# A change to a kernel

A Trainium2 kernel in raw Bass. Each change is traced through the code before it is run; then its result is given, and at the end why.

## The kernel

This version passes the check below. Parts that the changes do not touch are left out, as marked.

~~~python
from contextlib import ExitStack
import concourse.bass as bass
from concourse import mybir
F32 = mybir.dt.float32
F32R = mybir.dt.float32r
ALU = mybir.AluOpType
ACT = mybir.ActivationFunctionType
AX = mybir.AxisListType
P = 128
BATCH, SEQ, HID = 4, 256, 512
TOK = BATCH * SEQ
TT = TOK // P
KT = HID // P
NH, HD = 128, 64
NG = 8
GH = NH // NG
CH = P
TAPS = 4
INTER = NH * HD
XT = INTER // NG // P
WPG = 2 + 2 * XT
HALF = 512
HB = HALF // SEQ
STEPS = 2 * XT
UNITS = 4 + STEPS
OUTS = 16
SUMS = STEPS - 2
QUAD = XT // 2
PAIR = SEQ + CH
NE, RANK = 8, 16
LORA = NE * RANK
LN_EPS = 1e-5
RMS_EPS = 1e-5
# ... lines 34 to 37 left out
def place_constants(nc, ctx, m):
    def sb(name, shape, dt=F32):
        return ctx.enter_context(nc.sbuf_tensor(name, shape, dt))
    m.ident = sb("ident", [P, P])
    m.ones = sb("ones", [P, 1])
    m.res = sb("res", [P, TT, HID])
# ... lines 44 to 51 stand in the diff
    m.mv = sb("mv", [P, TT, 2])
    m.bank = [ctx.enter_context(nc.psum_tensor(f"bank{i}", [P, HALF], F32)) for i in range(8)]
class LayerNorm:
    NAMES = ["stats", "mv", "eps", "sqrt", "rstd", "nmr", "xn", "xt", "hhi", "hlo"]
# ... lines 56 to 62 left out
    def variances(self, dve, i):
        nc, m, s = self.nc, self.m, self.s
        first, end = self.batches[i]
# ... lines 66 to 71 left out
    def root(self, act, i):
        act.wait_ge(self.s["eps"], i + 1)
        r = self.rstd[:, slice(*self.batches[i])]
        self.nc.scalar.activation(r, r, ACT.Sqrt).then_inc(self.s["sqrt"], 1)
    def scales(self, dve, i):
        nc, s = self.nc, self.s
        at = slice(*self.batches[i])
# ... lines 79 to 83 left out
    def normalise(self, act, t):
        batch = [first <= t < end for first, end in self.batches].index(True)
        act.wait_ge(self.s["nmr"], batch + 1)
        if t >= 4:
            act.wait_ge(self.s["xt"], t - 3)
        self.nc.scalar.activation(self.xn[:, t % 4, :], self.m.res[:, t, :], ACT.Identity,
                                  scale=self.rstd[:, t:t + 1], bias=self.nmr[:, t:t + 1]).then_inc(self.s["xn"], 1)
    def transpose(self, pe, t):
# ... lines 92 to 94 left out
        for k in range(KT):
            last = self.nc.tensor.transpose(self.m.bank[t % 2][:, k * P:(k + 1) * P],
# ... lines 97 to 109 left out
def three_pass(nc, out, w_hi, w_lo, x_hi, x_lo, first, last):
    nc.tensor.matmul(out, w_hi, x_hi, start=first, stop=False)
    nc.tensor.matmul(out, w_hi, x_lo, start=False, stop=False)
    return nc.tensor.matmul(out, w_lo, x_hi, start=False, stop=last)
def semaphores(nc, ctx, prefix, names):
    return {n: ctx.enter_context(nc.semaphore(f"{prefix}_{n}")) for n in names}
def ffn_phase(nc, m, tag, x_dram, out_dram, base_wt, router_wt, lora_a, lora_b, dt_of=None, ln=None):
    with ExitStack() as ctx:
        def sb(name, shape, dt=F32):
            return ctx.enter_context(nc.sbuf_tensor(f"{tag}_{name}", shape, dt))
# ... lines 120 to 147 left out
        MID_BANK, LT_BANK, WT_BANK = m.bank[2], m.bank[3], m.bank[5]
# ... lines 149 to 409 left out
        def _(pe):
# ... lines 411 to 437 left out
            def transpose_weights(h):
# ... lines 439 to 441 left out
                for t in range(4):
                    last = nc.tensor.transpose(WT_BANK[:, t * P:(t + 1) * P], wide[:, h, t, :], m.ident[:, :])
                last.then_inc(s["wt"], 1)
            def base(t):
# ... lines 446 to 454 left out
                at = slice(t * P, (t + 1) * P)
# ... lines 456 to 458 left out
            def lora_b_products(t):
                h, at = t // 4, slice(t % 4 * P, (t % 4 + 1) * P)
# ... lines 461 to 512 left out
class DtPart:
    def __init__(self, nc, ctx, m, tag, xn, w_dt, dt_bias, ncs_dram, ip):
        def sb(name, shape, dt=F32):
            return ctx.enter_context(nc.sbuf_tensor(f"dt_{name}", shape, dt))
        self.nc, self.m, self.w_dt, self.dt_bias, self.ncs_dram, self.ip = nc, m, w_dt, dt_bias, ncs_dram, ip
# ... lines 518 to 557 left out
    def project(self, pe, h):
        nc, m, s = self.nc, self.m, self.s
        pe.wait_ge(s["w_lo"], 1)
        pe.wait_ge(self.ln.s["hlo"], 4 * h + 4)
        at = slice(h * HALF, (h + 1) * HALF)
        for k in range(KT):
            last = three_pass(nc, m.bank[3 - h][:, :], self.w_hi[:, k, :], self.w_lo[:, k, :],
                              m.h_hi[:, k, at], m.h_lo[:, k, at], k == 0, k == KT - 1)
        last.then_inc(s["dt"], 1)
# ... lines 567 to 589 left out
    def sums_on_dve(self, dve, h):
# ... lines 591 to 599 left out
        for t in range(4):
            at = slice(t * CH, (t + 1) * CH)
# ... lines 602 to 604 left out
        for t in range(4):
            at = slice(t * CH, (t + 1) * CH)
# ... lines 607 to 611 left out
    def transpose_rows(self, pe, h):
        nc, m, s = self.nc, self.m, self.s
        pe.wait_ge(s["cs"], 4 * h + 4)
        for src, bank in ((self.ncs, 4), (self.dt, 6)):
            for t in range(4):
                last = nc.tensor.transpose(m.bank[bank + h][:, t * NH:(t + 1) * NH],
# ... lines 618 to 621 left out
        for i, (dst, bank) in enumerate(((m.ncs, 4), (m.dtt, 6))):
# ... lines 623 to 626 left out
def first(g):
    return isinstance(g, int) and g == 0
# ... lines 629 to 631 left out
    st = u - 4
    return 2 + 2 * (st // 2), st % 2, 2 + st // 2
def w_freed(eng, s, g, w):
# ... lines 635 to 639 left out
    elif p == -2:
        eng.wait_ge(s["proj"], 1 + UNITS * g)
    elif p == -1:
        eng.wait_ge(s["gate"], 1 + STEPS * g)
    elif p < 2:
        eng.wait_ge(s["proj"], 1 + UNITS * g + p + 3)
    elif p % 2 == 0:
        eng.wait_ge(s["proj"], 1 + UNITS * g + 4 + p)
    else:
        eng.wait_ge(s["gate"], 1 + STEPS * g + p - 1)
# ... lines 650 to 655 stand in the diff
            return ctx.enter_context(nc.sbuf_tensor(f"mx_{name}", shape, dt))
        self.nc, self.m, self.w_in, self.conv_w, self.conv_b, self.d_skip = nc, m, w_in, conv_w, conv_b, d_skip
        self.s = semaphores(nc, ctx, "mx", [
            "const_in", "nw_in", "const", "proj", "gate", "xt", "y", "cb", "out", "ss",
            "evac", "th", "tg", "decay", "sq", "yhi", "whi", "wohi", "gcopy", "root",
            "tap", "conv", "mix", "xd", "sg", "ysb", "cbt", "gsum", "outsb", "ms", "inv", "wolo",
# ... lines 662 to 670 left out
        self.cb = sb("cb", [P, 2 + XT])
# ... lines 672 to 685 left out
    def round_w(self, act, g, w):
        act.wait_ge(self.raw_in[w % 3], 16 * (WPG // 3 * g + w // 3 + 1))
        w_freed(act, self.s, g, w)
        self.nc.scalar.activation(self.w_hi[:, w % 3, :, :], self.w_raw[:, w % 3, :, :],
                                  ACT.Copy).then_inc(self.s["whi"], 1)
# ... lines 691 to 694 left out
    def project(self, pe, g, u):
        nc, m, s = self.nc, self.m, self.s
        w, hf, _ = unit_of(u)
        pe.wait_ge(s["wlo"], 1 + WPG * g + w + 1)
        if not (first(g) and u < 2):
            pe.wait_ge(s["tap"], 1 + (TAPS - 1) * (UNITS * g + u - 1))
        at = slice(hf * HALF, (hf + 1) * HALF)
        for k in range(KT):
            last = three_pass(nc, m.bank[u % 2][:, :], self.w_hi[:, w % 3, k, :], self.w_lo[:, w % 3, k, :],
                              m.h_hi[:, k, at], m.h_lo[:, k, at], k == 0, k == KT - 1)
        last.then_inc(s["proj"], 1)
# ... lines 706 to 713 left out
    def evacuate(self, act, g, u):
        s = self.s
        _, _, c = unit_of(u)
        act.wait_ge(s["proj"], 1 + UNITS * g + u + 1)
        if u < 4:
            if not first(g):
                act.wait_ge(s["ysb"], 1 + STEPS * g + u - 3)
        elif u < 8:
            act.wait_ge(s["cb"], 1 + 2 * g + (u - 4) // 2 + 1)
        else:
            act.wait_ge(s["ysb"], 1 + STEPS * g + u - 7)
        self.nc.scalar.activation(self.acc[:, u % 4, :, :],
                                  self.m.bank[u % 2][:, :].rearrange("p (b t) -> p b t", b=HB),
                                  ACT.Identity, bias=self.cb[:, c:c + 1],
                                  scale=self.cw[:, c, TAPS - 1:TAPS]).then_inc(s["evac"], 1)
    def tap(self, dve, g, u, k):
        s = self.s
        _, _, c = unit_of(u)
        if k == 1:
            dve.wait_ge(s["evac"], 1 + UNITS * g + u + 1)
        else:
            dve.wait_ge(s["tap"], 1 + (TAPS - 1) * (UNITS * g + u) + k - 1)
        src = self.m.bank[u % 2][:, :].rearrange("p (b t) -> p b t", b=HB)
        dst = self.acc[:, u % 4, :, k:SEQ]
        self.nc.vector.scalar_tensor_tensor(dst, src[:, :, 0:SEQ - k], self.cw[:, c, TAPS - 1 - k:TAPS - k], dst,
                                            ALU.mult, ALU.add).then_inc(s["tap"], 1)
    def taps(self, dve, g, u):
        for k in range(1, TAPS):
            self.tap(dve, g, u, k)
def mixer_phase(nc, m, ip, norm_w, w_out, ncs_dram, next_ln):
    with ExitStack() as ctx:
        def sb(name, shape, dt=F32):
            return ctx.enter_context(nc.sbuf_tensor(f"mx_{name}", shape, dt))
        s, acc, d_raw, w_hi, w_lo = ip.s, ip.acc, ip.d_raw, ip.w_hi, ip.w_lo
# ... lines 748 to 755 stand in the diff
        gncs = sb("gncs", [P, TT, GH])
        csb = sb("csb", [P, 2, 2, HALF])
        th = sb("th", [P, 2, HALF])
        xd = sb("xd", [P, 2, HB * 2, 2, HD])
# ... lines 760 to 772 stand in the diff
        def loop_groups(eng, group):
# ... lines 774 to 779 stand in the diff
            def load_wo(g, j):
                sp.wait_ge(s["wolo"], 1 + XT * g + max(j - 1, 0))
                sp.dma_start(wo_raw[:, j % 2, :], w_out[g, j, :, :]).then_inc(wo_in[j % 2], 16)
            def load_cs(g, st):
                step_slot_freed(sp, s["decay"], g, st)
                src = ncs_dram[g, st // 2, :, st % 2, :].partition_broadcast(P)
                sp.dma_start(csb[:, st % 2, :, :], src).then_inc(cs_in[st % 2], 16)
            def load_norm_w(g):
                sp.wait_ge(s["wolo"], 1 + XT * g)
                sp.dma_start(nw[:, :], norm_w[g, :, :]).then_inc(s["nw_in"], 16)
# ... lines 790 to 797 left out
            def group(g, more):
                for st in range(STEPS):
# ... lines 800 to 807 left out
                    if st % 2 == 1 and (st + 1) // 2 < XT:
# ... lines 809 to 811 left out
                if more:
                    load_late(g + 1)
# ... lines 814 to 820 stand in the diff
                rows = csb[:, i, :, :].rearrange("p h (b l) -> p (h b) l", b=HB)
                nc.gpsimd.affine_select(out=rows[:, :, 0:CH], in_=rows[:, :, 0:CH], compare_op=ALU.is_ge, fill=MASKED,
                                        base=0, pattern=[[0, 2 * HB], [1, CH]],
                                        channel_multiplier=-1).then_inc(s["masked0"], 1)
                step_slot_freed(pool, s["y"], g, st)
                nc.gpsimd.affine_select(out=mix[:, i, :, :, :].rearrange("p h b l -> p (h b) l")[:, :, SEQ:PAIR],
                                        in_=rows[:, :, CH:SEQ], compare_op=ALU.is_ge, fill=MASKED,
                                        base=0, pattern=[[0, 2 * HB], [1, CH]],
                                        channel_multiplier=-1).then_inc(s["masked1"], 1)
# ... lines 830 to 842 stand in the diff
                pool.wait_ge(s["sq"], 1 + STEPS * g + st + 1)
                if st >= 4:
                    pool.wait_ge(s["ssum"], 1 + SUMS * g + st - 3)
                nc.gpsimd.tensor_tensor(ssum[:, i, :], ssum[:, i, :], sq[:, i, :], ALU.add).then_inc(s["ssum"], 1)
            mask_diagonals(0, 0)
            ip.remainder_w(pool, 0, 3)
            def group(g, more):
                for st in range(STEPS + 1):
                    if st + 1 < STEPS:
                        mask_diagonals(g, st + 1)
                    elif st + 1 == STEPS and more:
                        mask_diagonals(g + 1, 0)
                    if st >= 1:
                        gate_y(g, st - 1)
                    if st + 4 < WPG:
# ... lines 858 to 881 stand in the diff
            def tanh_conv(g, u):
                act.wait_ge(s["tap"], 1 + (TAPS - 1) * (UNITS * g + u + 1))
                act.wait_ge(s["conv"], 1 + UNITS * g + max(u - 1, 0))
                nc.scalar.activation(th[:, u % 2, :], acc[:, u % 4, :, :].rearrange("p b t -> p (b t)"),
                                     ACT.Tanh).then_inc(s["th"], 1)
            def decay_from_first(g, st):
                i, j, hf = st % 2, st // 2, st % 2
                act.wait_ge(s["masked0"], 1 + STEPS * g + st + 1)
# ... lines 890 to 895 left out
            def decay_from_second(g, st):
                i, j, hf = st % 2, st // 2, st % 2
                act.wait_ge(s["masked1"], 1 + STEPS * g + st + 1)
                for b in range(HB):
                    for hd in range(2):
                        tile, head = 2 * (HB * hf + b) + 1, 2 * j + hd
                        last = nc.scalar.activation(mix[:, i, hd, b, SEQ:PAIR], mix[:, i, hd, b, SEQ:PAIR], ACT.Exp,
                                                    bias=gncs[:, tile, head:head + 1], scale=-1.0)
                last.then_inc(s["decay"], 1)
            def tanh_gate(g, st):
# ... lines 906 to 933 stand in the diff
            evacuate(0, 2)
            decay_from_first(0, 0)
            evacuate(0, 3)
            tanh_conv(0, 2)
            decay_from_second(0, 0)
            ip.round_w(act, 0, 3)
# ... lines 940 to 947 stand in the diff
                    if not here and more:
                        act.wait_ge(s["const"], 1 + 5 * (g + 1) + 3)
                    if here or more:
                        decay_from_first(gn, stn)
                    if st + 4 < WPG:
# ... lines 953 to 1009 stand in the diff
                dve.wait_ge(s["th"], 1 + UNITS * g + u + 1)
                a = acc[:, u % 4, :, :].rearrange("p b t -> p (b t)")
                nc.vector.scalar_tensor_tensor(a, th[:, u % 2, :], 1.0, a, ALU.add, ALU.mult).then_inc(s["conv"], 1)
            def keep_bc(g, hf):
                dve.wait_ge(s["cb"], 1 + 2 * g + hf + 1)
                dve.wait_ge(s["mix"], 1 + STEPS * g)
                banks = Y_BANK if hf == 0 else O_BANK
                for b in range(HB):
                    last = nc.vector.tensor_copy(cbt[:, hf, b, :], banks[b][:, 0:PAIR])
                last.then_inc(s["cbt"], 1)
            def make_mix(g, st):
                i, hf = st % 2, st % 2
# ... lines 1022 to 1026 left out
                nc.vector.tensor_tensor(a, a, both, ALU.mult).then_inc(s["mix"], 1)
            def scale_x(g, st):
                i, j, hf = st % 2, st // 2, st % 2
                dve.wait_ge(s["xt"], 1 + STEPS * g + st + 1)
                dve.wait_ge(s["y"], 1 + STEPS * g + max(st - 1, 0))
                nc.vector.tensor_tensor(
                    xd[:, i, :, :, :], T_BANK[:, :].rearrange("p (t h c) -> p t h c", h=2, c=HD),
                    gdt[:, 4 * hf:4 * hf + 4, 2 * j:2 * j + 2].unsqueeze(3).to_broadcast([P, 4, 2, HD]),
                    ALU.mult).then_inc(s["xd"], 1)
# ... lines 1036 to 1045 stand in the diff
                a = sg[:, st % 2, :]
# ... lines 1047 to 1072 stand in the diff
                nc.vector.tensor_copy(gncs[:, :, :], m.ncs[:, :, bass.ds(g * GH, GH)]).then_inc(s["const"], 1)
            def head_constants(g):
                dve.wait_ge(s["xd"], 1 + STEPS * g)
                dve.wait_ge(s["ysb"], 1 + STEPS * g)
                nc.vector.tensor_scalar(dh[:, :], d_raw[:, :], 0.5, None, ALU.mult).then_inc(s["const"], 1)
                nc.vector.tensor_scalar(gdt[:, :, :], m.dtt[:, :, bass.ds(g * GH, GH)], 0.5, None,
                                        ALU.mult).then_inc(s["const"], 1)
# ... lines 1080 to 1082 left out
            silu_conv(0, 0)
            silu_conv(0, 1)
            taps(0, 2)
            taps(0, 3)
            silu_conv(0, 2)
# ... lines 1088 to 1187 stand in the diff
                    nc.tensor.matmul(banks[b][:, 0:SEQ], bb[:, 0:CH], cc, start=True, stop=True)
                    last = nc.tensor.matmul(banks[b][:, SEQ:PAIR], bb[:, CH:SEQ], cc[:, CH:SEQ],
                                            start=True, stop=True)
                last.then_inc(s["cb"], 1)
# ... lines 1192 to 1198 stand in the diff
                                               acc[:, st % 4, t // 2, t % 2 * CH:(t % 2 + 1) * CH], m.ident[:, :])
                last.then_inc(s["xt"], 1)
            def project_gate(g, st):
                w, hf = 3 + 2 * (st // 2), st % 2
                pe.wait_ge(s["wlo"], 1 + WPG * g + w + 1)
                pe.wait_ge(s["sg"], 1 + STEPS * g + st)
                at = slice(hf * HALF, (hf + 1) * HALF)
                for k in range(KT):
                    last = three_pass(nc, G_BANK[:, :], w_hi[:, w % 3, k, :], w_lo[:, w % 3, k, :],
                                      m.h_hi[:, k, at], m.h_lo[:, k, at], k == 0, k == KT - 1)
                last.then_inc(s["gate"], 1)
            def mix_tokens(g, st):
# ... lines 1211 to 1215 left out
                else:
                    pe.wait_ge(s["ysb"], 1 + STEPS * g + st - 1)
                for b in range(HB):
                    c0 = b * SEQ
                    for hd in range(2):
                        rows = slice(hd * HD, (hd + 1) * HD)
                        nc.tensor.matmul(Y_BANK[i][rows, c0:c0 + SEQ], xd[:, i, 2 * b, hd, :],
                                         mix[:, i, hd, b, 0:SEQ], start=True, stop=False)
                    for hd in range(2):
                        rows = slice(hd * HD, (hd + 1) * HD)
# ... lines 1226 to 1247 stand in the diff
                for t in range(4):
                    last = nc.tensor.matmul(T_BANK[:, 4 * hf + t:4 * hf + t + 1], ssum[:, hf, t * P:(t + 1) * P],
                                            m.ones[:, :], start=True, stop=True)
                last.then_inc(s["ss"], 1)
# ... lines 1252 to 1291 stand in the diff
    with ExitStack() as ctx:
        place_constants(nc, ctx, m)
        ip = InProj(nc, ctx, m, w_in, conv_w, conv_b, d_skip)
# ... lines 1295 to 1299 left out
def kernel(**inputs):
# ... lines 1301 to 1304 left out
    tiles = a["attn_in_proj_w"].reshape(-1, P, KT, P).transpose(0, 3, 2, 1)
# ... lines 1306 to 1311 left out
    arrays = {
# ... lines 1313 to 1319 left out
        "norm_w": a["attn_norm_w"].reshape(NG, XT, P).transpose(0, 2, 1),
        "w_out": a["attn_out_proj_w"].T.reshape(NG, XT, P, HID),
        "base_wt": a["ffn_base_W"].T.reshape(KT, P, HID).transpose(1, 0, 2).reshape(P, KT * HID),
        "router_wt": a["ffn_router_W"].T.reshape(KT, P, NE).transpose(1, 0, 2),
        "lora_a": a["ffn_lora_A"].transpose(1, 0, 2).reshape(KT, P, LORA).transpose(1, 0, 2),
# ... lines 1325 to 1331 stand in the diff
    out = nc.dram_tensor("out", (TOK, HID), F32, kind="ExternalOutput").ap()
    program(nc, ncs_dram=ncs_dram, out=out, **aps)
    r = run_bass_kernel_spmd(nc, [{f"in_{k}": v for k, v in arrays.items()}], core_ids=[0])
    return r.results[0]["out"].reshape(BATCH, SEQ, HID)
~~~

## The check

Each version is built for the chip and then run in the instruction-level simulator with its race detector on. The run must end, and the outputs must be finite and agree with the reference within bounds. A version can fail by a data race, a semaphore race, a deadlock, NaN or inf, wrong values, a read of memory that it has not written, or a refusal by the build. The simulator fills memory that was never written with NaN and refuses most reads of bytes that still belong to an earlier tile.

## Change 1, to the kernel above

~~~diff
--- before.py
+++ after.py
@@ -44,8 +44,6 @@
     m.gacc = sb("gacc", [P, TT, HID])
     m.h_hi = sb("h_hi", [P, KT, TOK], F32R)
     m.h_lo = sb("h_lo", [P, KT, TOK], F32R)
-    m.yg_hi = sb("yg_hi", [P, QUAD, 2, HALF], F32R)
-    m.yg_lo = sb("yg_lo", [P, QUAD, 2, HALF], F32R)
     m.ncs = sb("ncs", [P, TT, NH])
     m.dtt = sb("dtt", [P, TT, NH])
     m.stat = sb("stat", [P, TT, 6])
@@ -650,6 +648,9 @@
 def start_at_one(eng, sems):
     for sem in sems:
         eng.sem_inc(sem, 1)
+def start_after_quad(eng, sems):
+    for sem in sems:
+        eng.sem_inc(sem, 1 + XT)
 class InProj:
     def __init__(self, nc, ctx, m, w_in, conv_w, conv_b, d_skip):
         def sb(name, shape, dt=F32):
@@ -748,8 +749,10 @@
         wo_in = [ctx.enter_context(nc.semaphore(f"mx_wo_in{i}")) for i in range(2)]
         cs_in = [ctx.enter_context(nc.semaphore(f"mx_cs_in{i}")) for i in range(2)]
         wo_raw = sb("wo_raw", [P, 2, HID])
-        wo_hi = sb("wo_hi", [P, QUAD, HID], F32R)
-        wo_lo = sb("wo_lo", [P, QUAD, HID], F32R)
+        wo_hi = sb("wo_hi", [P, XT, HID], F32R)
+        wo_lo = sb("wo_lo", [P, XT, HID], F32R)
+        yt_hi = sb("yt_hi", [P, 2, QUAD, P], F32R)
+        yt_lo = sb("yt_lo", [P, 2, QUAD, P], F32R)
         nw = sb("nw", [P, XT])
         dh = sb("dh", [P, XT])
         gdt = sb("gdt", [P, TT, GH])
@@ -760,13 +763,16 @@
         mix = sb("mix", [P, 2, 2, HB, PAIR])
         cbt = sb("cbt", [P, 2, HB, PAIR])
         sg = sb("sg", [P, 2, HALF])
-        y = sb("y", [P, 2, HALF])
+        y = sb("y", [P, STEPS, HALF])
         sq = sb("sq", [P, 2, HALF])
         ssum = sb("ssum", [P, 2, HALF])
-        rms = sb("rms", [P, 2, 4])
+        rms = sb("rms", [P, TT])
         B_UNIT, C_UNIT = 0, 1
         next_ln.xn = csb[:, :, :, :].rearrange("p i h n -> p (i h) n")
         G_BANK, T_BANK, Y_BANK, O_BANK = m.bank[2], m.bank[3], m.bank[4:6], m.bank[6:8]
+        def y_tile(q, hf, t):
+            rows = y[:, XT * q:XT * (q + 1), :].rearrange("p (r h) n -> p r h n", h=2)
+            return rows[:, :, hf, t * P:(t + 1) * P]
         def step_slot_freed(eng, sem, g, st):
             if not (first(g) and st == 0):
                 eng.wait_ge(sem, 1 + STEPS * g + st - 1)
@@ -774,6 +780,20 @@
             with eng.Fori(0, NG - 1) as g:
                 group(g, True)
             group(NG - 1, False)
+        def loop_halves(eng, steps, tail):
+            half = XT + 1
+            steps(0, range(half), True)
+            with eng.Fori(0, NG - 1) as g:
+                steps(g, range(half, STEPS), True)
+                tail(g, True)
+                steps(g + 1, range(half), True)
+            steps(NG - 1, range(half, STEPS), False)
+            tail(NG - 1, False)
+        def tile_of_step(p):
+            q = 1 if p < XT else 0
+            return q, p % XT // 4, p % 4
+        def has_tile(g, p):
+            return p >= XT or not first(g)
         block = ctx.enter_context(nc.Block())
         @block.sync
         def _(sp):
@@ -814,7 +834,8 @@
             loop_groups(sp, group)
         @block.gpsimd
         def _(pool):
-            start_at_one(pool, [s["yg"], s["ylo"], s["ssum"], s["masked0"], s["masked1"]])
+            start_at_one(pool, [s["yg"], s["ssum"], s["masked0"], s["masked1"]])
+            start_after_quad(pool, [s["ylo"]])
             def mask_diagonals(g, st):
                 i = st % 2
                 pool.wait_ge(cs_in[i], 16 * (STEPS // 2 * g + st // 2 + 1))
@@ -830,13 +851,11 @@
             def gate_y(g, st):
                 pool.wait_ge(s["ysb"], 1 + STEPS * g + st + 1)
                 pool.wait_ge(s["sg"], 1 + STEPS * g + st + 1)
-                i = st % 2
-                nc.gpsimd.tensor_tensor(y[:, i, :], y[:, i, :], sg[:, i, :], ALU.mult).then_inc(s["yg"], 1)
-            def split_y(g, st):
-                i = st % 2
-                pool.wait_ge(s["yhi"], 1 + STEPS * g + st + 1)
-                nc.gpsimd.tensor_tensor(m.yg_lo[:, st // 2 % QUAD, i, :], y[:, i, :],
-                                        m.yg_hi[:, st // 2 % QUAD, i, :].bitcast(F32),
+                nc.gpsimd.tensor_tensor(y[:, st, :], y[:, st, :], sg[:, st % 2, :], ALU.mult).then_inc(s["yg"], 1)
+            def split_tile(g, p):
+                q, hf, t = tile_of_step(p)
+                pool.wait_ge(s["yhi"], 1 + STEPS * g + p + 1)
+                nc.gpsimd.tensor_tensor(yt_lo[:, p % 2, :, :], y_tile(q, hf, t), yt_hi[:, p % 2, :, :].bitcast(F32),
                                         ALU.subtract).then_inc(s["ylo"], 1)
             def sum_squares(g, st):
                 i = st % 2
@@ -858,24 +877,29 @@
                         ip.remainder_w(pool, g, st + 4)
                     elif more:
                         ip.remainder_w(pool, g + 1, st + 4 - WPG)
-                    if st >= 1:
-                        split_y(g, st - 1)
+                    if st + 1 < STEPS:
+                        if has_tile(g, st + 1):
+                            split_tile(g, st + 1)
+                    elif st == STEPS:
+                        split_tile(g + 1, 0)
                     if st >= 3:
                         sum_squares(g, st - 1)
                 if more:
                     ip.remainder_w(pool, g + 1, 3)
             for g in range(NG):
                 group(g, g + 1 < NG)
+            for p in range(1, XT):
+                split_tile(NG, p)
         @block.scalar
         def _(act):
-            start_at_one(act, [s["th"], s["tg"], s["decay"], s["sq"], s["yhi"], s["wohi"],
-                               s["gcopy"], s["root"]])
+            start_at_one(act, [s["th"], s["tg"], s["decay"], s["sq"], s["wohi"], s["gcopy"], s["root"]])
+            start_after_quad(act, [s["yhi"]])
             def split_wo(g, j):
                 act.wait_ge(wo_in[j % 2], 16 * (XT // 2 * g + j // 2 + 1))
                 if j == 0:
                     act.wait_ge(s["nw_in"], 16 * g + 16)
-                act.wait_ge(s["out"], 1 + OUTS * g + (8 if j >= QUAD else 0))
-                nc.scalar.activation(wo_hi[:, j % QUAD, :], wo_raw[:, j % 2, :], ACT.Copy,
+                act.wait_ge(s["out"], 1 + STEPS * g + (XT if j >= QUAD else 0))
+                nc.scalar.activation(wo_hi[:, j, :], wo_raw[:, j % 2, :], ACT.Copy,
                                      scale=nw[:, j:j + 1]).then_inc(s["wohi"], 1)
             def evacuate(g, u):
                 ip.evacuate(act, g, u)
@@ -906,28 +930,28 @@
                 act.wait_ge(s["gate"], 1 + STEPS * g + st + 1)
                 act.wait_ge(s["yg"], 1 + STEPS * g + max(st - 1, 0))
                 nc.scalar.activation(sg[:, st % 2, :], G_BANK[:, :], ACT.Tanh, scale=0.5).then_inc(s["tg"], 1)
-            def round_y(g, st):
-                q, i = st // 8, st % 2
-                act.wait_ge(s["yg"], 1 + STEPS * g + st + 1)
-                act.wait_ge(s["out"], 1 + OUTS * g + (4 * (i + 1) if q else 0))
-                nc.scalar.activation(m.yg_hi[:, st // 2 % QUAD, i, :], y[:, i, :], ACT.Copy).then_inc(s["yhi"], 1)
+            def round_tile(g, p):
+                q, hf, t = tile_of_step(p)
+                act.wait_ge(s["yg"], 1 + STEPS * g + (XT - 1 + hf if q == 0 else hf - 1))
+                act.wait_ge(s["out"], 1 + STEPS * g + p - 1)
+                nc.scalar.activation(yt_hi[:, p % 2, :, :], y_tile(q, hf, t), ACT.Copy).then_inc(s["yhi"], 1)
             def square(g, st):
                 i = st % 2
+                act.wait_ge(s["yg"], 1 + STEPS * g + st + 1)
                 if st < 2:
                     act.wait_ge(s["ss"], 1 + 2 * g)
                 else:
                     act.wait_ge(s["ssum"], 1 + SUMS * g + max(st - 3, 0))
-                nc.scalar.activation(ssum[:, i, :] if st < 2 else sq[:, i, :], y[:, i, :],
+                nc.scalar.activation(ssum[:, i, :] if st < 2 else sq[:, i, :], y[:, st, :],
                                      ACT.Square).then_inc(s["sq"], 1)
-            def keep_quad(g, hf, tiles):
-                for t in tiles:
-                    n = 4 * hf + t
-                    act.wait_ge(s["out"], 1 + OUTS * g + n + 1)
-                    act.wait_ge(s["outsb"], 1 + 8 * g)
-                    nc.scalar.activation(m.gacc[:, n, :], O_BANK[n % 2][:, :], ACT.Copy).then_inc(s["gcopy"], 1)
-            def root(g, hf):
-                act.wait_ge(s["ms"], 1 + 2 * g + hf + 1)
-                nc.scalar.activation(rms[:, hf, :], rms[:, hf, :], ACT.Sqrt).then_inc(s["root"], 1)
+            def keep_first_quad(g, p):
+                n = p - XT
+                act.wait_ge(s["out"], 1 + STEPS * g + p + 1)
+                act.wait_ge(s["outsb"], 1 + TT * g + n + 1)
+                nc.scalar.activation(m.gacc[:, n, :], O_BANK[p % 2][:, :], ACT.Copy).then_inc(s["gcopy"], 1)
+            def root(g):
+                act.wait_ge(s["ms"], 1 + g + 1)
+                nc.scalar.activation(rms[:, :], rms[:, :], ACT.Sqrt).then_inc(s["root"], 1)
             act.wait_ge(s["const"], 1 + 3)
             tanh_conv(0, 0)
             tanh_conv(0, 1)
@@ -940,8 +964,8 @@
             tanh_conv(0, 3)
             evacuate(0, 4)
             tanh_conv(0, 4)
-            def group(g, more):
-                for st in range(STEPS):
+            def steps(g, these, more):
+                for st in these:
                     here = st + 1 < STEPS
                     if here or more:
                         gn, stn, un = (g, st + 1, st + 5) if here else (g + 1, 0, 0)
@@ -953,57 +977,59 @@
                         ip.round_w(act, g, st + 4)
                     elif more:
                         ip.round_w(act, g + 1, st + 4 - WPG)
+                    if st > XT:
+                        keep_first_quad(g, st - 1)
+                    if here or more:
+                        evacuate(gn, un)
                     if st >= 1:
-                        round_y(g, st - 1)
-                    if st in (8, 9):
                         square(g, st - 1)
-                        keep_quad(g, st - 8, range(2))
-                        decay_from_second(g, st + 1)
-                        keep_quad(g, st - 8, range(2, 4))
-                        evacuate(g, st + 5)
-                    else:
-                        if here or more:
-                            evacuate(gn, un)
-                        if st >= 1:
-                            square(g, st - 1)
-                        if here or more:
-                            decay_from_second(gn, stn)
-                    if st in (0, 2, 4, 6):
-                        split_wo(g, st // 2)
-                    if st in (9, 11, 13, 15):
-                        split_wo(g, (st - 1) // 2)
+                    if here and has_tile(g, st + 1):
+                        round_tile(g, st + 1)
+                    if here or more:
+                        decay_from_second(gn, stn)
                     tanh_gate(g, st)
                     if here or more:
                         tanh_conv(gn, un)
-                round_y(g, STEPS - 1)
-                square(g, STEPS - 1)
+                    if st % 2 == 0:
+                        split_wo(g, st // 2)
+            def tail(g, more):
+                keep_first_quad(g, STEPS - 1)
+                round_tile(g + 1, 0)
                 if more:
                     evacuate(g + 1, 1)
+                    square(g, STEPS - 1)
                     ip.round_w(act, g + 1, 2)
-                root(g, 0)
-                if more:
                     tanh_conv(g + 1, 1)
                     evacuate(g + 1, 2)
                     tanh_conv(g + 1, 2)
                     evacuate(g + 1, 3)
-                root(g, 1)
-                if not more:
+                    tanh_conv(g + 1, 3)
+                    ip.round_w(act, g + 1, 3)
+                    evacuate(g + 1, 4)
+                    tanh_conv(g + 1, 4)
+                    root(g)
+                else:
+                    square(g, STEPS - 1)
+                    round_tile(NG, 1)
+                    root(g)
+                    for p in range(2, 6):
+                        round_tile(NG, p)
                     next_ln.root(act, 0)
-                    for t in range(4):
-                        next_ln.normalise(act, t)
+                    next_ln.normalise(act, 0)
+                    next_ln.normalise(act, 1)
+                    round_tile(NG, 6)
+                    next_ln.normalise(act, 2)
+                    next_ln.normalise(act, 3)
+                    round_tile(NG, 7)
                     for t in range(4):
                         next_ln.round(act, t)
                     next_ln.root(act, 1)
-                if more:
-                    ip.round_w(act, g + 1, 3)
-                    tanh_conv(g + 1, 3)
-                    evacuate(g + 1, 4)
-                    tanh_conv(g + 1, 4)
-            loop_groups(act, group)
+            loop_halves(act, steps, tail)
         @block.vector
         def _(dve):
-            start_at_one(dve, [s["conv"], s["mix"], s["xd"], s["sg"], s["ysb"], s["cbt"], s["gsum"],
-                               s["outsb"], s["ms"], s["inv"], s["wolo"]])
+            start_at_one(dve, [s["conv"], s["mix"], s["xd"], s["sg"], s["ysb"], s["cbt"],
+                               s["ms"], s["inv"], s["wolo"]])
+            start_after_quad(dve, [s["gsum"], s["outsb"]])
             def taps(g, u):
                 ip.taps(dve, g, u)
             def silu_conv(g, u):
@@ -1036,10 +1062,9 @@
             def skip_y(g, st):
                 i, j = st % 2, st // 2
                 dve.wait_ge(s["y"], 1 + STEPS * g + st + 1)
-                dve.wait_ge(s["sq"], 1 + STEPS * g + max(st - 1, 0))
-                dve.wait_ge(s["ylo"], 1 + STEPS * g + max(st - 1, 0))
+                dve.wait_ge(s["ylo"], 1 + STEPS * g + (XT if st >= XT else 0))
                 x = acc[:, st % 4, :, :].rearrange("p b t -> p (b t)")
-                nc.vector.scalar_tensor_tensor(y[:, i, :], x, dh[:, j:j + 1], Y_BANK[i][:, :],
+                nc.vector.scalar_tensor_tensor(y[:, st, :], x, dh[:, j:j + 1], Y_BANK[i][:, :],
                                                ALU.mult, ALU.add).then_inc(s["ysb"], 1)
             def silu_gate(g, st):
                 dve.wait_ge(s["tg"], 1 + STEPS * g + st + 1)
@@ -1047,26 +1072,26 @@
                 nc.vector.scalar_tensor_tensor(a, a, 1.0, G_BANK[:, :], ALU.add, ALU.mult).then_inc(s["sg"], 1)
             def split_wo(g, j):
                 dve.wait_ge(s["wohi"], 1 + XT * g + j + 1)
-                nc.vector.scalar_tensor_tensor(wo_lo[:, j % QUAD, :], wo_raw[:, j % 2, :], nw[:, j:j + 1],
-                                               wo_hi[:, j % QUAD, :].bitcast(F32),
+                nc.vector.scalar_tensor_tensor(wo_lo[:, j, :], wo_raw[:, j % 2, :], nw[:, j:j + 1],
+                                               wo_hi[:, j, :].bitcast(F32),
                                                ALU.mult, ALU.subtract).then_inc(s["wolo"], 1)
-            def mean_square(g, hf):
-                dve.wait_ge(s["ss"], 1 + 2 * g + hf + 1)
-                dve.wait_ge(s["outsb"], 1 + 8 * g)
-                nc.vector.tensor_scalar(rms[:, hf, :], T_BANK[:, 4 * hf:4 * hf + 4], 1.0 / (XT * P), RMS_EPS,
+            def mean_square(g):
+                dve.wait_ge(s["ss"], 1 + 2 * g + 2)
+                dve.wait_ge(s["outsb"], 1 + TT * g + TT)
+                nc.vector.tensor_scalar(rms[:, :], T_BANK[:, 0:TT], 1.0 / (XT * P), RMS_EPS,
                                         ALU.mult, ALU.add).then_inc(s["ms"], 1)
-            def inverse(g, hf):
-                dve.wait_ge(s["root"], 1 + 2 * g + hf + 1)
-                nc.vector.reciprocal(rms[:, hf, :], rms[:, hf, :]).then_inc(s["inv"], 1)
-                dve.wait_ge(s["inv"], 1 + 2 * g + hf + 1)
+            def inverse(g):
+                dve.wait_ge(s["root"], 1 + g + 1)
+                nc.vector.reciprocal(rms[:, :], rms[:, :]).then_inc(s["inv"], 1)
             def add_quads(g, n):
-                dve.wait_ge(s["gcopy"], 1 + 8 * g + 8)
-                dve.wait_ge(s["out"], 1 + OUTS * g + 8 + n + 1)
+                dve.wait_ge(s["gcopy"], 1 + TT * (g - 1) + n + 1)
+                dve.wait_ge(s["out"], 1 + STEPS * g + n + 1)
                 nc.vector.tensor_tensor(m.gacc[:, n, :], O_BANK[n % 2][:, :], m.gacc[:, n, :],
                                         ALU.add).then_inc(s["gsum"], 1)
             def add_group(g, n):
-                dve.wait_ge(s["gsum"], 1 + 8 * g + n + 1)
-                nc.vector.scalar_tensor_tensor(m.res[:, n, :], m.gacc[:, n, :], rms[:, n // 4, n % 4:n % 4 + 1],
+                dve.wait_ge(s["inv"], 1 + g)
+                dve.wait_ge(s["gsum"], 1 + TT * g + n + 1)
+                nc.vector.scalar_tensor_tensor(m.res[:, n, :], m.gacc[:, n, :], rms[:, n:n + 1],
                                                m.res[:, n, :], ALU.mult, ALU.add).then_inc(s["outsb"], 1)
             def decay_constants(g):
                 dve.wait_ge(s["decay"], 1 + STEPS * g)
@@ -1088,100 +1113,86 @@
             silu_conv(0, 3)
             keep_bc(0, 0)
             taps(0, 4)
-            def group(g, more):
-                for st in range(STEPS):
+            keep_bc(0, 1)
+            def steps(g, these, more):
+                for st in these:
                     if st >= 1:
                         skip_y(g, st - 1)
                     silu_conv(g, st + 4)
-                    if st == 1:
-                        keep_bc(g, 1)
                     make_mix(g, st)
                     scale_x(g, st)
                     here = st + 1 < STEPS
                     gn, un = (g, st + 5) if here else (g + 1, 0)
                     if here or more:
-                        ip.tap(dve, gn, un, 1)
-                    if here or more:
-                        ip.tap(dve, gn, un, 2)
-                    if st in (2, 4, 6):
-                        split_wo(g, st // 2 - 1)
-                    elif st == 7:
-                        split_wo(g, 3)
-                    elif st in (11, 13, 15):
-                        split_wo(g, (st - 3) // 2)
-                    if here or more:
-                        ip.tap(dve, gn, un, 3)
+                        ip.taps(dve, gn, un)
                     silu_gate(g, st)
+                    if st % 2 == 1:
+                        split_wo(g, st // 2)
+                    if 1 <= st <= XT and has_tile(g, st - 1):
+                        add_quads(g, st - 1)
+                        add_group(g, st - 1)
                     if st == STEPS - 2 and more:
                         ip.conv_constants(dve, g + 1)
                         decay_constants(g + 1)
-                split_wo(g, 7)
+            def tail(g, more):
                 skip_y(g, STEPS - 1)
                 if more:
                     silu_conv(g + 1, 0)
                     head_constants(g + 1)
-                mean_square(g, 0)
-                if more:
                     taps(g + 1, 1)
-                add_quads(g, 0)
-                if more:
                     silu_conv(g + 1, 1)
-                add_quads(g, 1)
-                inverse(g, 0)
-                add_group(g, 0)
-                add_group(g, 1)
-                add_quads(g, 2)
-                add_group(g, 2)
-                add_quads(g, 3)
-                add_group(g, 3)
-                if more:
                     taps(g + 1, 2)
+                    silu_conv(g + 1, 2)
+                    taps(g + 1, 3)
                     keep_bc(g + 1, 0)
-                    silu_conv(g + 1, 2)
-                mean_square(g, 1)
-                if not more:
+                    mean_square(g)
+                    silu_conv(g + 1, 3)
+                    taps(g + 1, 4)
+                    keep_bc(g + 1, 1)
+                    inverse(g)
+                else:
+                    add_quads(NG, 0)
+                    add_quads(NG, 1)
+                    mean_square(g)
+                    inverse(g)
+                    add_group(NG, 0)
+                    add_group(NG, 1)
+                    for n in (2, 3):
+                        add_quads(NG, n)
+                        add_group(NG, n)
                     for n in range(4):
-                        dve.wait_ge(s["outsb"], 1 + 8 * g + n + 1)
+                        dve.wait_ge(s["outsb"], 1 + TT * NG + n + 1)
                         next_ln.statistics(n)
                     next_ln.variances(dve, 0)
-                if more:
-                    taps(g + 1, 3)
-                add_quads(g, 4)
-                if more:
-                    silu_conv(g + 1, 3)
-                else:
+                    add_quads(NG, 4)
                     next_ln.scales(dve, 0)
-                add_quads(g, 5)
-                inverse(g, 1)
-                add_group(g, 4)
-                add_group(g, 5)
-                if not more:
+                    add_quads(NG, 5)
+                    add_group(NG, 4)
+                    add_group(NG, 5)
                     for n in (4, 5):
-                        dve.wait_ge(s["outsb"], 1 + 8 * g + n + 1)
+                        dve.wait_ge(s["outsb"], 1 + TT * NG + n + 1)
                         next_ln.statistics(n)
                         next_ln.remainder(dve, n - 4)
-                if more:
-                    taps(g + 1, 4)
-                add_quads(g, 6)
-                add_group(g, 6)
-                if not more:
-                    dve.wait_ge(s["outsb"], 1 + 8 * g + 7)
+                    add_quads(NG, 6)
+                    add_group(NG, 6)
+                    dve.wait_ge(s["outsb"], 1 + TT * NG + 7)
                     next_ln.statistics(6)
                     next_ln.variances(dve, 1)
                     next_ln.remainder(dve, 2)
                     next_ln.remainder(dve, 3)
-                add_quads(g, 7)
-                add_group(g, 7)
-            loop_groups(dve, group)
+                    add_quads(NG, 7)
+                    add_group(NG, 7)
+            loop_halves(dve, steps, tail)
         @block.tensor
         def _(pe):
-            start_at_one(pe, [s["gate"], s["xt"], s["y"], s["cb"], s["out"], s["ss"]])
+            start_at_one(pe, [s["gate"], s["xt"], s["y"], s["cb"], s["ss"]])
+            start_after_quad(pe, [s["out"]])
             def b_dot_c(g, hf):
                 pe.wait_ge(s["conv"], 1 + UNITS * g + 2 * hf + 2)
                 if hf == 0:
                     pe.wait_ge(s["ysb"], 1 + STEPS * g)
                 else:
-                    pe.wait_ge(s["outsb"], 1 + 8 * g)
+                    pe.wait_ge(s["gcopy"], 1 + TT * g)
                 banks = Y_BANK if hf == 0 else O_BANK
                 for b in range(HB):
                     bb, cc = acc[:, 2 * hf + B_UNIT, b, :], acc[:, 2 * hf + C_UNIT, b, :]
@@ -1192,7 +1203,7 @@
             def transpose_x(g, st):
                 pe.wait_ge(s["conv"], 1 + UNITS * g + st + 5)
                 if st == 0:
-                    pe.wait_ge(s["ms"], 1 + 2 * g)
+                    pe.wait_ge(s["ms"], 1 + g)
                 pe.wait_ge(s["xd"], 1 + STEPS * g + st)
                 for t in range(2 * HB):
                     last = nc.tensor.transpose(T_BANK[:, t * P:(t + 1) * P],
@@ -1226,22 +1237,23 @@
                         last = nc.tensor.matmul(Y_BANK[i][rows, c0 + CH:c0 + SEQ], xd[:, i, 2 * b + 1, hd, :],
                                                 mix[:, i, hd, b, SEQ:PAIR], start=False, stop=True)
                 last.then_inc(s["y"], 1)
-            def project_out(g, q, hf, tiles=range(4)):
-                pe.wait_ge(s["ylo"], 1 + STEPS * g + 8 * q + 7 + hf)
-                pe.wait_ge(s["wolo"], 1 + XT * g + QUAD * (q + 1))
-                for t in tiles:
-                    n = 8 * q + 4 * hf + t
-                    if n < 2:
-                        pe.wait_ge(s["cbt"], 1 + 2 * g + 2)
-                    elif n < 10:
-                        pe.wait_ge(s["gcopy"], 1 + 8 * g + n - 1)
-                    else:
-                        pe.wait_ge(s["gsum"], 1 + 8 * g + n - 9)
-                    for r in range(QUAD):
-                        at = slice(t * P, (t + 1) * P)
-                        last = three_pass(nc, O_BANK[n % 2][:, :], m.yg_hi[:, r, hf, at], m.yg_lo[:, r, hf, at],
-                                          wo_hi[:, r, :], wo_lo[:, r, :], r == 0, r == QUAD - 1)
-                    last.then_inc(s["out"], 1)
+            def project_out(g, p):
+                q = tile_of_step(p)[0]
+                i, bank = p % 2, O_BANK[p % 2]
+                pe.wait_ge(s["ylo"], 1 + STEPS * g + p + 1)
+                pe.wait_ge(s["wolo"], 1 + XT * g + (QUAD if q == 0 else 0))
+                if p > XT + 1:
+                    pe.wait_ge(s["gcopy"], 1 + TT * g + p - XT - 1)
+                elif p >= 2:
+                    pe.wait_ge(s["gsum"], 1 + TT * g + p - 1)
+                elif isinstance(g, int) and g == NG:
+                    pe.wait_ge(s["gcopy"], 1 + TT * g - 1 + p)
+                else:
+                    pe.wait_ge(s["cbt"], 1 + 2 * g + 2)
+                for r in range(QUAD):
+                    last = three_pass(nc, bank[:, :], yt_hi[:, i, r, :], yt_lo[:, i, r, :],
+                                      wo_hi[:, QUAD * q + r, :], wo_lo[:, QUAD * q + r, :], r == 0, r == QUAD - 1)
+                last.then_inc(s["out"], 1)
             def sum_over_channels(g, hf):
                 pe.wait_ge(s["ssum"], 1 + SUMS * g + SUMS - 1 + hf)
                 pe.wait_ge(s["xd"], 1 + STEPS * g + STEPS)
@@ -1252,40 +1264,42 @@
             ip.project(pe, 0, 3)
             b_dot_c(0, 0)
             ip.project(pe, 0, 4)
-            def group(g, more):
-                for st in range(STEPS):
+            b_dot_c(0, 1)
+            def steps(g, these, more):
+                for st in these:
                     if st + 1 < STEPS:
                         ip.project(pe, g, st + 5)
                     elif more:
                         ip.project(pe, g + 1, 0)
                     transpose_x(g, st)
-                    if st == 0:
-                        b_dot_c(g, 1)
                     project_gate(g, st)
+                    if has_tile(g, st):
+                        project_out(g, st)
                     mix_tokens(g, st)
-                    if st in (7, 8):
-                        project_out(g, 0, st - 7)
+            def tail(g, more):
                 if more:
                     ip.project(pe, g + 1, 1)
-                sum_over_channels(g, 0)
-                project_out(g, 1, 0)
-                if more:
+                    sum_over_channels(g, 0)
                     ip.project(pe, g + 1, 2)
+                    ip.project(pe, g + 1, 3)
                     b_dot_c(g + 1, 0)
-                    ip.project(pe, g + 1, 3)
-                sum_over_channels(g, 1)
-                project_out(g, 1, 1, range(2))
-                if more:
+                    sum_over_channels(g, 1)
                     ip.project(pe, g + 1, 4)
-                    project_out(g, 1, 1, range(2, 4))
+                    b_dot_c(g + 1, 1)
                 else:
+                    project_out(NG, 0)
+                    sum_over_channels(g, 0)
+                    project_out(NG, 1)
+                    sum_over_channels(g, 1)
+                    for p in range(2, 6):
+                        project_out(NG, p)
                     for t in (0, 1):
                         next_ln.transpose(pe, t)
-                    project_out(g, 1, 1, range(2, 3))
+                    project_out(NG, 6)
                     for t in (2, 3):
                         next_ln.transpose(pe, t)
-                    project_out(g, 1, 1, range(3, 4))
-            loop_groups(pe, group)
+                    project_out(NG, 7)
+            loop_halves(pe, steps, tail)
 def program(nc, x, w_in, w_dt, conv_w, conv_b, dt_bias, d_skip, norm_w, w_out, base_wt, router_wt, lora_a, lora_b,
             ncs_dram, out):
     m = Chip()
@@ -1325,7 +1339,7 @@
         "lora_b": a["ffn_lora_B"].reshape(LORA, HID),
     }
     arrays = {k: np.ascontiguousarray(v) for k, v in arrays.items()}
-    nc = bacc.Bacc("TRN2", target_bir_lowering=False, num_devices=1)
+    nc = bacc.Bacc("TRN2", target_bir_lowering=False, num_devices=1, dynamic_dma_scratch_size=1024)
     aps = {k: nc.dram_tensor(f"in_{k}", v.shape, mybir.dt.from_np(v.dtype), kind="ExternalInput").ap()
            for k, v in arrays.items()}
     ncs_dram = nc.dram_tensor("cs_rows", (NG, XT, 2, 2, HALF), F32, kind="Internal").ap()
~~~

### Trace

1. Hunks in order.
 - Constants: `yg_hi`/`yg_lo` leave the chip object.
 - `start_after_quad` starts a semaphore at 1 + XT = 9.
 - `wo_hi`/`wo_lo` grow to XT rows; `yt_hi`/`yt_lo` are new, two slots; `y` grows to 16 steps; `rms` is flat; `y_tile`, `loop_halves`, `tile_of_step`, `has_tile` are new.
 - Pool: `gate_y` on `y[:, st]`, `split_tile`, `ylo` from 9.
 - ACT: `round_tile`, `square` with its own `yg` wait, `keep_first_quad`, one `root`, `split_wo` at even steps, new tail.
 - DVE: `skip_y` loses its `sq` wait; `add_quads`/`add_group` move to the next group's steps 1 to 8; one `mean_square`/`inverse`; `keep_bc(.,1)` moves earlier.
 - PE: one `project_out` per step, `b_dot_c(.,1)` earlier, new tail.
 - Builder: `dynamic_dma_scratch_size=1024`.

2. Constants: XT = 8, STEPS = 16, QUAD = 4, TT = 8, NG = 8, GH = 16. `tile_of_step`: p = 0..7 is the second quad of group g-1, p = 8..15 the first quad of g. Group 0 skips eight tiles, which the start value 9 replaces for `yhi`, `ylo`, `out`, `gsum` and `outsb`. Each is raised by the engine that also starts it.

3. Space, in bytes per partition.
 - Chip: 512 + 4 + 4×16384 + 2×4096 + 192 + 64 = 74500.
 - InProj, shapes inferred from use: three weight buffers of 6144, `acc` 8192, `cb` 40, `cw` 160, `d_raw` 32 = 26856.
 - Mixer: `wo_raw` 4096, `wo_hi`+`wo_lo` 32768, `yt` 8192, `nw`+`dh` 64, `gdt`+`gncs` 1024, `csb` 8192, `th` 4096, `xd` 4096, `mix` 12288, `cbt` 6144, `sg` 4096, `y` 32768, `sq`+`ssum` 8192, `rms` 32 = 126048.
 - Sum 227404. The Trainium skill's SBUF page gives 224 KiB active on trn2 less the descriptor scratch; with 1024 reserved, about 228,200 remain. The margin is about 800 bytes for a few small unprinted tensors (LayerNorm scalars, raw constants). It fits on what is printed, narrowly; hidden sizes are not shown. The printed loads are on `sp`, which is not software descriptor generation, so the smaller ring is not stressed there.

4. Does `round_tile` read finished `y`? For q = 0, hf = 0 it reads steps 0, 2, 4, 6 and waits `yg` ≥ 1+16g+7, covering steps 0..6. For hf = 1 the wait is +8. For q = 1 it reads steps 8..14 of g-1 and waits 1+16g-1, which is fifteen steps of g-1; hf = 1 waits 1+16g. All correct. Slot p%2 is freed by `out` ≥ 1+16g+p-1, exactly tile p-2; in group 0, p = 8 asks for 8 and holds 9. `yt_lo` inherits this through `yhi`.

5. Can `skip_y` overwrite `y` too early without the `sq` wait? For st < 8, `ylo` ≥ 1+16g means tile 15 of g-1 is split, so all first-quad readers are done. `square(g-1, 0..7)` remains: Pool's `sum_squares(12)` waits for `sq` through step 12 before Pool reaches `split_tile` of tile 15, whose increment DVE awaits. For st ≥ 8, `ylo` ≥ 1+16g+8 closes tiles 0..7, and `sum_squares(g-1, 15)` is earlier on Pool. No gap.

6. O banks. Tiles 2..9 wait `gsum` ≥ 1+8g+p-1, the add of tile p-2. Tiles 10..15 wait `gcopy` ≥ 1+8g+p-9, and `keep_first_quad(p-2)` gives 1+8g+(p-10)+1, equal. Tiles 0 and 1 wait `cbt` ≥ 1+2g+2, hence `keep_bc(g,1)` has emptied both banks; `b_dot_c(g,1)` waited `gcopy` ≥ 1+8g, all eight copies. In group 0, tile 8 asks `gsum` ≥ 8, already met; is the `b_dot_c(0,1)` result still being read? No: `keep_bc(0,1)` precedes every `make_mix` on DVE, and PE has passed seven later `y` rounds. For g = NG, `gcopy` ≥ 64 and 65 match copies of tiles 14 and 15.

7. `gacc` and `rms`. `keep_first_quad` waits `outsb` ≥ 1+8g+n+1, which is `add_group(g,n)` of the previous group's sum. `add_quads(g,n)` waits `gcopy` ≥ 1+8(g-1)+n+1, the earlier copy. `add_group` waits `inv` ≥ 1+g, after `inverse(g-1)`. `mean_square(g)` waits `outsb` ≥ 1+8g+8, so no old `rms` reader remains. `transpose_x(g,0)` waits `ms` ≥ 1+g, protecting T_BANK.

8. Output weights. ACT `split_wo` j < 4 waits `out` ≥ 1+16g (tiles 8..15 of g-1 done), j ≥ 4 waits +8 (tiles 0..7 of g done). DVE finishes j at step 2j+1; tile 8 asks `wolo` +4, reached at step 7; tile 0 of g+1 asks 1+8(g+1), reached at step 15. `load_wo` waits j-1, so the raw slot is free.

9. Deadlock in a middle step, st = 5. PE tile 5 needs Pool's split at trip 4, ACT's round at step 4 and DVE's `add_quads(3)` at step 4. ACT step 4 squares step 3, needing `gate_y(3)` on Pool trip 4 before the split, and `skip_y(3)` at the start of DVE step 4, which needs PE `mix_tokens(3)`. `add_quads(3)` needs PE tile 3. Every edge points to an earlier PE step.

10. Tail, `more`. PE: project 1, sum 0, project 2, 3, `b_dot_c(0)`, sum 1, project 4, `b_dot_c(1)`. Sum 0 needs square 14 from ACT step 15. Project 3 needs taps of unit 1, which DVE runs after `skip_y(15)`. Sum 1 needs `sum_squares(15)`; Pool first does `gate_y(15)`, `remainder_w(.,2)` (after ACT's `square(15)` and `round_w`), and `split_tile(g+1,0)`, already rounded. DVE taps 2, taps 3, `keep_bc(0)`, `mean_square` follow PE; `tanh_conv(4)` follows taps 4, then `root`, then `inverse`. No cycle.

11. Last tail. PE tile 0, sum 0, tile 1, sum 1; DVE adds 0 and 1 before `mean_square`; ACT rounds tile 1 before `root` and tile 2 after it, needing only tile 0. `round_tile(7)` needs tile 5, before PE's first transposes. ACT's `round` follows, so transposes 2 and 3 have no loop to tile 7; their internal waits are unprinted.

12. `loop_halves` with `g + 1`: `first` tests for an int, so the loop's first-half tiles run, while group 0 omits them in the literal call. Pool is unrolled with st = 0..14 giving tiles 1..15 and st = 16 tile 0 of the next; counts agree. Operands: `yt` is F32R written by ACT and Pool in SBUF; no GpSimd instruction touches PSUM.

13. The riskiest new access is `skip_y` rewriting `y[:, st]`, closed by `dve.wait_ge(s["ylo"], 1 + STEPS * g + (XT if st >= XT else 0))`. The residual doubts are the narrow space margin and any unprinted use of the removed names. A pass is forecast.

Verdict before the run: it passes the check (chance of passing: 80 in 100).

### Result

The version passed the check. It also gave the right result on a Trainium2 chip.

## Why change 1 passed

A near version failed with a data race:

~~~text
RaceCondition: Single-core race (core 0)
READ(gacc) without proper synchronization with prior op WRITE(gacc) which is DVE instruction #262, but this READ is only synchronized with DVE instructions through #259.
Prior Instruction I-5423 : DVE TensorTensor wait:S[mx_out]>=R[DVE_tmp_5375] out=[dt.float32@gacc_set+3584:[[4096, 128], [1, 512]]] in=[dt.float32@bank7_set:[[512, 128], [1, 512]], dt.float32@gacc_set+3584:[[4096, 128], [1, 512]]] op=AluOpType.add  update:S[mx_gsum]++1
[cut]
~~~

From that version to this one:

~~~diff
--- before.py
+++ after.py
@@ -782,10 +782,11 @@
             group(NG - 1, False)
         def loop_halves(eng, steps, tail):
-            steps(0, range(XT), True)
+            half = XT + 1
+            steps(0, range(half), True)
             with eng.Fori(0, NG - 1) as g:
-                steps(g, range(XT, STEPS), True)
+                steps(g, range(half, STEPS), True)
                 tail(g, True)
-                steps(g + 1, range(XT), True)
-            steps(NG - 1, range(XT, STEPS), False)
+                steps(g + 1, range(half), True)
+            steps(NG - 1, range(half, STEPS), False)
             tail(NG - 1, False)
         def tile_of_step(p):
~~~

The delicate place is where the Python-time test in `has_tile` meets the hardware loop. `first(g)` is true only for a literal 0. Inside `Fori`, `g` is a register, so `has_tile(g, p)` holds for every p, even on trip 0. DVE runs `add_quads(g, st - 1)` and `add_group(g, st - 1)` for `1 <= st <= XT`, so tile 7 belongs to step 8. `half = XT + 1` puts step 8 into the literal call `steps(0, range(half), True)`, where tile 7's add is skipped; the starting value 9 stands in for it.

In the near version step 8 fell inside the loop. On trip 0 `add_quads(0, 7)` ran on waits already met: `gcopy` 1+8(-1)+8 = 1 and `out` 1+8 = 9. `add_group(0, 7)` then waited for `gsum` 1+0+8 = 9, the starting value, so nothing ordered its read after that write.

The message fits: the write is at offset 3584 = 7×512 of `gacc`, from bank7, which is `O_BANK[1]`. The reader is not named; likely it is that `add_group`. The deciding rule comes from the code: register groups pass `has_tile`, and the starting values count exactly eight skipped tiles.

The trace in hindsight. No step's conclusion is false here; step 6 undercounts by one, since PE issues `mix_tokens(0, 0)` to `mix_tokens(0, 7)`, eight rounds and not seven, before tile 8, which does not weaken its argument. The nearest to the cause is step 12, "group 0 omits them in the literal call". It is true, but it does not test that tile 7 is added at DVE step 8, nor why the split is XT + 1. Step 13 instead called the `skip_y` rewrite the riskiest access. The `gsum`, `gcopy` and `outsb` counts of steps 6 and 7 recount correctly, given the eight skipped tiles. Step 3 rested on unprinted tensor sizes beside its margin of about 800 bytes, and step 11 on unprinted waits; the pass settles that the version fits and that its tail ends.

To carry over. When a software pipeline skips its first group by a Python-time test and offsets its semaphores to match, check for each engine that every skipped action lies in a call with the literal index, including one that trails its step by one.
